# A change to a kernel

A Trainium2 kernel in raw Bass. Each change is traced through the code before it is run; then its result is given, and at the end why.

## The inputs

From the reference program:

~~~python
kernel_name = 'mk_xattn_ffn_d2_seqx_r4_d4caa7'
~~~

The reference program's inputs, by name, type and shape:

~~~text
x: float32 [32, 112, 256]
ctx_1024: float32 [32, 375, 256]
L0_xattn_Wk: float32 [256, 256]
L0_xattn_Wv: float32 [256, 256]
L0_xattn_bv: float32 [256]
L0_xattn_Wq: float32 [256, 256]
L0_xattn_bq: float32 [256]
L0_xattn_Wo: float32 [256, 256]
L0_xattn_bo: float32 [256]
L0_ffn_gate_kernel: float32 [256, 16]
L0_ffn_gate_bias: float32 [16]
L0_ffn_w_gate: float32 [16, 256, 128]
L0_ffn_w_up: float32 [16, 256, 128]
L0_ffn_w_down: float32 [16, 128, 256]
L0_ffn_sw_gate: float32 [256, 256]
L0_ffn_sw_up: float32 [256, 256]
L0_ffn_sw_down: float32 [256, 256]
L1_xattn_Wq: float32 [256, 256]
L1_xattn_bq: float32 [256]
L1_xattn_Wk: float32 [256, 256]
L1_xattn_bk: float32 [256]
L1_xattn_Wv: float32 [256, 256]
L1_xattn_bv: float32 [256]
L1_xattn_Wo: float32 [256, 256]
L1_xattn_bo: float32 [256]
L1_ffn_ew: float32 [6, 3]
L1_ffn_act_w: float32 [6]
L1_ffn_We: float32 [20, 256, 256]
L1_ffn_be: float32 [20, 256]
L1_ffn_Wq: float32 [6, 256, 256]
L1_ffn_Wk: float32 [6, 256, 256]
L1_ffn_Wv: float32 [6, 256, 256]
L1_ffn_Wo: float32 [6, 256, 256]
L1_ffn_ln_g: float32 [256]
L1_ffn_ln_b: float32 [256]
~~~

## The kernel

This version passes the check below. Parts that the changes do not touch are left out, as marked.

~~~python
from contextlib import ExitStack
import concourse.bass as bass
import numpy as np
from concourse import mybir
ALU = mybir.AluOpType
ACT = mybir.ActivationFunctionType
AX = mybir.AxisListType.X
F32 = mybir.dt.float32
F32R = mybir.dt.float32r
BF16 = mybir.dt.bfloat16
I32 = mybir.dt.int32
P = 128
B, S, D = 32, 112, 256
SC = 375
NT, CT = 3, 125
NB = 4
T = NB * S
G = B // NB
DC = D // P
E, M = 16, 128
NG, GE = 4, 4
XH, XD = 16, 16
NODES, PREV = 6, 5
FH, FD = 8, 32
STRIPS = 4
L0_EPS, DAG_EPS = 1e-5, 1e-6
MASKED = -1e30
DAG = []
_at = 0
for _c in range(NODES):
    _n = min(_c + 1, PREV)
    DAG.append(((_c - 1, _at + _n - 1), (_c - _n, _at), (_c - _n + _n // 2, _at + _n // 2)))
    _at += _n
HB = NB // 2
TH = HB * S
WINDOWS = 2 * (NODES + 1)
LAST = WINDOWS
def window_sets(w):
    batches = range(w % 2 * HB, w % 2 * HB + HB)
    return [(c, b, par) for c in range(DC) for b in batches for par in range(2 if w < 2 else 1)]
SETS, _n = [], 0
for _w in range(WINDOWS):
    SETS.append([(_n + i, *s) for i, s in enumerate(window_sets(_w))])
    _n += len(SETS[-1])
def lag(w):
    return 3 if w < 2 else 2
def steps(w):
    return len(SETS[w]) + lag(w)
def pieces(w):
    if w == 0:
        return {1: [("out", LAST)], 3: [("keys", 0)], 5: [("turn", 0)], 7: [("queries", 0)],
                8: [("values", 0), ("values_end", 0)], 9: [("final", LAST - 1)], 10: [("final", LAST)]}
    if w == 1:
        return {2: [("out", 1)], 7: [("turn", 1)], 8: [("edge", 1), ("keys", 1)], 9: [("queries", 1)],
                10: [("values", 1), ("values_end", 1)]}
    if w == 2:
        return {1: [("out", 2)], 4: [("turn", 2)],
                5: [(name, 2) for name in ("edge", "keys", "queries", "values", "values_end")]}
    if w < WINDOWS - 1:
        return {0: [("keys", w)], 2: [("out", w)], 3: [("edge", w)], 4: [("values", w), ("queries", w)],
                5: [("values_end", w)]}
    return {0: [("keys", -1)], 2: [("out", w)], 3: [("turn", -1)], 4: [("queries", -1)],
            5: [("values", -1), ("values_end", -1)]}
NORM_X3 = {1: ((1, 3), (1, 4), (1, 5), (1, 6), (1, 7)), 2: ((2, 2), (2, 3), (2, 3), (2, 3), (2, 4))}
NORM_FROM, NORM_STEPS = 3, 9
FINAL_DONE = NORM_FROM + (NORM_STEPS - 1) // 2
NORMS = {1: 0, 2: HB, "final": 2 * HB, -1: 2 * HB + NB}
SHARED_KEYS = (1, 2)
ORDER = [piece for w in range(WINDOWS) for i in range(steps(w)) for piece in pieces(w).get(i, [])]
BANK_ORDER = [piece for piece in ORDER if piece[0] != "values_end"]
NODE_OUTS = [r for name, r in ORDER if name == "out" and r > 2]
def rows(ap):
    return ap.rearrange("(c p) n -> p c n", p=P)
def build(nc, a, out):
    with ExitStack() as ctx:
        def sb(name, shape, dt=F32):
            return ctx.enter_context(nc.sbuf_tensor(name, shape, dt))
        def sem(name):
            return ctx.enter_context(nc.semaphore(name))
        bank = [ctx.enter_context(nc.psum_tensor(f"bank{i}", [P, 512], F32)) for i in range(8)]
        x2_dram = nc.dram_tensor("x2_scratch", [B * S, D], F32, kind="Internal").ap()
# ... lines 82 to 84 left out
        with ExitStack() as phase1_only:
            def sb_r(name, shape):
                return phase1_only.enter_context(nc.sbuf_tensor(name, shape, F32R))
# ... lines 88 to 98 left out
        earlier = sb("earlier", [S, E * E])
# ... lines 100 to 115 left out
        ARENA = 33800
        arena = sb("arena", [P, ARENA])
        at = [0]
        def cut(*shape):
            n = int(np.prod(shape))
            v = arena[:, at[0]:at[0] + n]
            at[0] += n
            assert at[0] <= ARENA, at[0]
            names = "abcd"[:len(shape)]
            if len(shape) == 1:
                return v
            return v.rearrange(f"p ({' '.join(names)}) -> p {' '.join(names)}", **dict(zip(names, shape)))
        score0 = cut(DC, D)
        value0 = cut(DC, D)
        gatek = cut(DC, E)
        w_gate = cut(E + 2, DC, M)
        w_up = cut(E + 2, DC, M)
        w_down = cut(E + 2, D)
        tiles_at = at[0]
        ARENA_PHASE0 = 28 * DC * D
        at[0] = ARENA - ARENA_PHASE0
        wk0, wq0, wv0, wo0 = cut(DC, D), cut(DC, D), cut(DC, D), cut(DC, D)
        weT = cut(2 * NODES, DC, D)
        wkv = cut(2 * NODES, DC, D)
        at[0] = tiles_at
        xg, xnext = cut(NB, D), cut(NB, D)
        assert at[0] <= ARENA - ARENA_PHASE0
        xn, x1, xb = cut(NB, D), cut(NB, D), cut(NB, D)
        xnT, qT = cut(DC, T), cut(DC, T)
        ctxg, ctxT = cut(NB, NT, D), cut(DC, NB * SC)
        shared_at = at[0]
        pr0 = cut(NB, SC)
        oT = cut(DC, T)
        pT0 = cut(2, NT * S)
        at[0] = shared_at
        sig, choice = cut(NB, E), cut(NB, E)
        pmax, padd = cut(NB * NG, 2), cut(NB * NG, 2)
        gscore = cut(NB * NG)
        gless, glink = cut(NB, NG * NG), cut(NB, NG * NG)
        grank, gback = cut(NB, NG), cut(NB, NG)
        rank, back = cut(NB, E), cut(NB, E)
        comb, csum = cut(NB, E), cut(NB)
        less = cut(NB, E * E)
        th, inter = cut(2, T), cut(2, T)
        h1, h2 = cut(2, T), cut(2, T)
        at[0] = 0
        yg, x3 = cut(NB, D), cut(NB, D)
        cT = cut(DC, T)
        node = [cut(DC, T) for _ in range(NODES + 1)]
        keys = cut(DC, NB, STRIPS, S)
        qhT = cut(2, DC, T)
        aT = cut(DC, T)
        vx = cut(2, NB, D)
        vv = cut(NB, D)
        SLOTS = 3
        pr, pn = cut(SLOTS, STRIPS * S), cut(SLOTS, STRIPS * S)
        pT = cut(SLOTS, STRIPS * S)
        ynT = cut(DC, T)
        yn = cut(NB, D)
        res, yf = cut(NB, D), cut(NB, D)
        ident_h = cut(S // 2).bitcast(BF16)
        causal_h = cut(STRIPS * S // 2).bitcast(BF16)
        stats = sb("stats", [S, NB, 6])
        mv = sb("mv", [S, NB, 2])
        rs_v, rs_y, rs_t = sb("rs_v", [S, NB]), sb("rs_y", [S, NB]), sb("rs_t", [S, NB])
        RING = 8
        nmax, nbias = sb("nmax", [S, RING, NB]), sb("nbias", [S, RING, NB])
        rsum, rinv = sb("rsum", [S, RING, NB]), sb("rinv", [S, RING, NB])
        attn_loaded = sem("attn_loaded")
        fuse_loaded = sem("fuse_loaded")
        fused = sem("fused")
        fused_copied = sem("fused_copied")
        loaded = sem("loaded")
        inputs_used = sem("inputs_used")
        vec = sem("vec")
        norm_ready = sem("norm_ready")
        turned = sem("turned")
        xnT_ready = sem("xnT_ready")
        q_ps, q_ready = sem("q_ps"), sem("q_ready")
        s_ps, max_ready = sem("s_ps"), sem("max_ready")
        exp_done = sem("exp_done")
        t_ps, t_copied = sem("t_ps"), sem("t_copied")
        o_ps, o_ready = sem("o_ps"), sem("o_ready")
        out_ps = sem("out_ps")
        bias_added = sem("bias_added")
        logit_ps, sig_ready = sem("logit_ps"), sem("sig_ready")
        comb_ready, combT_ps, combT_ready = sem("comb_ready"), sem("combT_ps"), sem("combT_ready")
        gu_ps, th_ready = sem("gu_ps"), sem("th_ready")
        gu_hi, gu_lo = sem("gu_hi"), sem("gu_lo")
        dn_hi, dn_lo = sem("dn_hi"), sem("dn_lo")
        in_hi, in_lo = sem("in_hi"), sem("in_lo")
        x_hi, x_lo = sem("x_hi"), sem("x_lo")
        h1_done, h2_done = sem("h1_done"), sem("h2_done")
        cb_ps, inter_ready, down_ps = sem("cb_ps"), sem("inter_ready"), sem("down_ps")
        k_ps, k_ready = sem("k_ps"), sem("k_ready")
        v_ps, v_ready = sem("v_ps"), sem("v_ready")
        k_shared = sem("k_shared")
        e_ps, e_ready = sem("e_ps"), sem("e_ready")
        rinv_ready, normed = sem("rinv_ready"), sem("normed")
        x3_ready, node_ready = sem("x3_ready"), sem("node_ready")
        fin_ps, fin_ready = sem("fin_ps"), sem("fin_ready")
        zeroed = sem("zeroed")
        scaled = sem("scaled")
        result = sem("result")
        x_loaded = sem("x_loaded")
        x1_free = sem("x1_free")
        wo_loaded, edge_q_loaded = sem("wo_loaded"), sem("edge_q_loaded")
        rest_loaded = sem("rest_loaded")
        stored = sem("stored")
        go_pe, go_act, go_dve, go_pool = sem("go_pe"), sem("go_act"), sem("go_dve"), sem("go_pool")
        counts = {}
        block = ctx.enter_context(nc.Block())
        PROJECTION_BANKS = (4, 5, 7)
        def projection_bank(name, r):
            return bank[PROJECTION_BANKS[BANK_ORDER.index((name, r)) % 3]]
        def nth(name, r, alone):
            return 1 if alone else [q for what, q in ORDER if what == name].index(r) + 1
        def nth_node(r, alone):
            return 1 if alone else NODE_OUTS.index(r) + 1
        @block.sync
        def _(sp):
            def release(*engines):
                sp.sem_clear(range(attn_loaded.num, x1_free.num + 1))
                for s in engines or (go_pe, go_act, go_dve, go_pool):
                    sp.sem_inc(s, 1)
            def load(dst, src, done):
                counts[done.name] = counts.get(done.name, 0) + 16
                sp.dma_start(dst, src).then_inc(done, 16)
            def to_all(dst, src):
                load(dst, src.partition_broadcast(dst.shape[0]), attn_loaded)
# ... lines 246 to 274 left out
            for c in range(DC):
                chunk = slice(c * P, (c + 1) * P)
                load(w_gate[:, 2:, c], a["L0_ffn_w_gate"][:, chunk, :].rearrange("e p m -> p e m"), rest_loaded)
                load(w_up[:, 2:, c], a["L0_ffn_w_up"][:, chunk, :].rearrange("e p m -> p e m"), rest_loaded)
# ... lines 279 to 282 left out
            load(x_wq[:], rows(a["L1_xattn_WqT"]), rest_loaded)
            load(x_wk[:], rows(a["L1_xattn_WkT"]), rest_loaded)
            load(x_wv[:], rows(a["L1_xattn_WvT"]), rest_loaded)
            load(x_wo[:], rows(a["L1_xattn_WoT"]), rest_loaded)
            def load_x(g):
                sp.dma_start(xg[0:S], a["x"][bass.ds(g * T, T), :].rearrange("(b s) d -> s b d", s=S)).then_inc(x_loaded, 16)
            def load_context(g):
                for b in range(NB):
                    sp.dma_start(ctxg[0:CT, b], a["ctx"][bass.ds((g * NB + b) * SC, SC), :].rearrange(
                        "(t p) d -> p t d", p=CT)).then_inc(loaded, 16)
                sp.dma_start(ctxT[:], a["ctxT"][:, bass.ds(g * NB * SC, NB * SC)].rearrange(
                    "(c p) s -> p c s", p=P)).then_inc(loaded, 16)
            def wait_stored():
                sp.wait_ge(stored, 16)
                sp.sem_clear(stored)
            LOADS = 16 * (1 + NB)
            sp.wait_ge(result, 1)
            release(go_pe, go_act, go_pool)
            load_context(0)
            sp.wait_ge(loaded, LOADS)
            sp.wait_ge(q_ready, DC)
            sp.wait_ge(bias_added, 1)
            sp.wait_ge(rest_loaded, counts[rest_loaded.name])
            release()
            def group1(g, first, last):
                if last:
                    sp.sem_inc(x_loaded, 16)
                else:
                    load_x(g + 1)
                if not first:
                    wait_stored()
                sp.sem_inc(x1_free, 1)
                if not last:
                    sp.wait_ge(inputs_used, 1)
                    load_context(g + 1)
                sp.wait_ge(bias_added, 1)
                sp.wait_ge(result, 2)
                sp.dma_start(x2_dram[bass.ds(g * T, T), :].rearrange("(b s) d -> s b d", s=S), x1[0:S]).then_inc(stored, 16)
                if not last:
                    sp.wait_ge(loaded, LOADS)
                    release()
            group1(0, True, False)
            with sp.Fori(1, G - 1) as g:
                group1(g, False, False)
            group1(G - 1, False, True)
            wait_stored()
            def load_group2(g):
                sp.dma_start(yg[0:S], x2_dram[bass.ds(g * T, T), :].rearrange("(b s) d -> s b d", s=S)).then_inc(loaded, 16)
                for c in range(DC):
                    sp.dma_start(cT[:, c].rearrange("p (b s) -> p b s", b=NB),
                                 a["ctxT"][c * P:(c + 1) * P, bass.ds(g * NB * SC, NB * SC)].rearrange(
                                     "p (b s) -> p b s", b=NB)[:, :, 0:S]).then_inc(loaded, 16)
            release()
            LOADS2 = 16 * (1 + DC)
            load_group2(0)
            for i in range(NODES):
                sp.dma_start(f_wo[:, i], rows(a["L1_ffn_Wo"][i])).then_inc(wo_loaded, 16)
            for i in range(NODES):
                sp.dma_start(f_edge[:, i], rows(a["L1_ffn_We"][DAG[i][0][1]])).then_inc(edge_q_loaded, 16)
                sp.dma_start(f_wq[:, i], rows(a["L1_ffn_Wq"][i])).then_inc(edge_q_loaded, 16)
            sp.wait_ge(zeroed, 2)
            for s in (k_ready, v_ready, q_ready):
                sp.wait_ge(s, 1)
            release()
            def store_group2(g):
                sp.wait_ge(result, 1)
                sp.dma_start(out[bass.ds(g * T, T), :].rearrange("(b s) d -> s b d", s=S), yf[0:S]).then_inc(stored, 16)
                wait_stored()
            def group2(g, first, last):
                sp.wait_ge(inputs_used, 1)
                if last:
                    sp.sem_inc(loaded, LOADS2)
                else:
                    load_group2(g + 1)
                if first:
                    sp.wait_ge(result, 1)
                else:
                    store_group2(g - 1)
                for s, name in ((k_ready, "keys"), (v_ready, "values"), (q_ready, "queries")):
                    sp.wait_ge(s, nth(name, -1, False))
                sp.wait_ge(o_ready, WINDOWS)
                release()
            group2(0, True, False)
            with sp.Fori(1, G - 1) as g:
                group2(g, False, False)
            group2(G - 1, False, True)
            store_group2(G - 1)
        @block.tensor
        def _(pe):
            mm = nc.tensor.matmul
            pe.wait_ge(attn_loaded, counts[attn_loaded.name])
            jobs = [(wq0, wk0), (wv0, wo0)] + [(weT[:, i], wkv[:, i]) for i in range(2 * NODES)]
            for i, (lhsT, rhs) in enumerate(jobs):
# ... lines 376 to 379 left out
                for o in range(DC):
                    for c in range(DC):
                        last = mm(bank[i % 8][:, o * D:(o + 1) * D], lhsT[:, c, o * P:(o + 1) * P], rhs[:, c, :],
                                  start=(c == 0), stop=(c == DC - 1))
                last.then_inc(fused, 1)
            i = len(jobs)
            pe.wait_ge(fused_copied, i - 7)
            for o in range(DC):
                for c in range(DC):
                    mm(bank[i % 8][:, o:o + 1], wk0[:, c, o * P:(o + 1) * P], raw_bq0[:, c:c + 1],
                       start=(c == 0), stop=(c == DC - 1))
            for k in range(2 * NODES):
                for o in range(DC):
                    for c in range(DC):
                        last = mm(bank[i % 8][:, 2 + 2 * k + o:3 + 2 * k + o], wkv[:, k, c, o * P:(o + 1) * P],
                                  be_in[:, 1 + k // NODES, k % NODES, c:c + 1], start=(c == 0), stop=(c == DC - 1))
            last.then_inc(fused, 1)
            i += 1
            pe.wait_ge(fused_copied, i - 7)
            for c in range(DC):
                last = mm(bank[i % 8][0:S, 0:D], raw_bv0[:, c:c + 1].to_broadcast([P, S]), wo0[:, c, :],
                          start=(c == 0), stop=(c == DC - 1))
            last.then_inc(fused, 1)
            def go():
                pe.wait_ge(go_pe, 1)
                pe.sem_clear(go_pe)
            def project(bank0, w, xT, done):
                for o in range(DC):
                    for c in range(DC):
                        last = mm(bank[bank0 + o][:, 0:T], w[:, c, o * P:(o + 1) * P], xT[:, c, :],
                                  start=(c == 0), stop=(c == DC - 1))
                    last.then_inc(done, 1)
            def next_queries(bank0, alone=False):
                for b in range(NB):
                    if not alone:
                        pe.wait_ge(norm_ready, b + 1)
                    for c in range(DC):
                        col = c * TH + b % HB * S
                        last = nc.tensor.transpose(bank[bank0 + b // HB][:, col:col + S], xnext[0:S, b, c * P:(c + 1) * P],
                                                   ident[0:S, 0:S])
                    if b % HB == HB - 1:
                        last.then_inc(turned, 1)
                pe.wait_ge(xnT_ready, 2)
                project(bank0 + 2, score0, xnT, q_ps)
            go()
            next_queries(4, alone=True)
            with pe.Fori(0, G):
                go()
                for b in range(NB):
                    for c in range(DC):
                        last = mm(bank[4 + b][0:S, 0:SC], qT[:, c, b * S:(b + 1) * S],
                                  ctxT[:, c, b * SC:(b + 1) * SC], start=(c == 0), stop=(c == DC - 1))
                    last.then_inc(s_ps, 1)
                for i in range(NB + 1):
# ... lines 434 to 441 left out
                    if i >= 1:
                        b = i - 1
                        pe.wait_ge(t_copied, b + 1)
                        for c in range(DC):
                            for t in range(NT):
                                col = c * TH + b % HB * S
                                last = mm(bank[2 + b // HB][:, col:col + S], ctxg[0:CT, b, t, c * P:(c + 1) * P],
                                          pT0[0:CT, b % 2, t * S:(t + 1) * S], start=(t == 0), stop=(t == NT - 1))
                        last.then_inc(o_ps, 1)
                for b in range(NB):
                    pe.wait_ge(o_ready, b // HB + 1)
                    for c in range(DC):
                        last = mm(bank[b // 2][0:S, (b % 2) * D:(b % 2 + 1) * D], oT[:, c, b * S:(b + 1) * S],
                                  value0[:, c, :], start=(c == 0), stop=(c == DC - 1))
                    if b % 2:
# ... lines 457 to 467 left out
                for b in range(NB):
                    pe.wait_ge(xnT_ready, 2 + b // HB + 1)
                    for c in range(DC):
                        last = mm(bank[2][0:S, b * E:(b + 1) * E], xnT[:, c, b * S:(b + 1) * S], gatek[:, c, :],
                                  start=(c == 0), stop=(c == DC - 1))
                last.then_inc(logit_ps, 1)
                def down(k):
                    pe.wait_ge(dn_lo, k + 1)
                    pe.wait_ge(in_lo, k + 1)
                    for b in range(NB):
                        for i, (hl, whl) in enumerate(((0, 0), (0, 1), (1, 0))):
                            last = mm(bank[b // 2][0:S, (b % 2) * D:(b % 2 + 1) * D],
                                      inr[:, k % 2, hl, b * S:(b + 1) * S], w_dn[:, k % 2, whl, :],
                                      start=(k == 0 and b % 2 == 0 and i == 0), stop=(k == E + 1 and i == 2),
                                      skip_group_check=True)
                    last.then_inc(down_ps, 1)
                pe.wait_ge(x_lo, 2)
                for k in range(E + 4):
                    if k < E + 2:
# ... lines 487 to 489 left out
                        for w, bk in ((0, 4), (1, 6)):
                            for c in range(DC):
                                for i, (hl, xhl) in enumerate(((0, 0), (0, 1), (1, 0))):
                                    last = mm(bank[bk + k % 2][:, 0:T], w_gu[:, k % 2, w, c, hl, :], xr[:, c, xhl, :],
                                              start=(c == 0 and i == 0), stop=(c == DC - 1 and i == 2))
                        last.then_inc(gu_ps, 1)
# ... lines 496 to 502 left out
                    if 2 <= k - 1 < E + 2:
# ... lines 504 to 506 left out
                        for hl in range(2):
                            last = mm(bank[2 + (k - 1) % 2][:, 0:T], ident_e[:, k - 3:k - 2].to_broadcast([E, P]),
                                      combr[:, hl, :], start=(hl == 0), stop=(hl == 1))
                        last.then_inc(cb_ps, 1)
# ... lines 511 to 513 left out
            def next_bank(name, r, s, n):
                if len(readouts) >= 3:
                    pe.wait_ge(*readouts[-3])
                readouts.append((s, n))
                return projection_bank(name, r)
            def project_half(bk, w, xT, h, done):
                for o in range(DC):
                    for i in range(DC):
                        last = mm(bk[:, o * TH:(o + 1) * TH], w[:, i, o * P:(o + 1) * P], xT[:, i, h * TH:(h + 1) * TH],
                                  start=(i == 0), stop=(i == DC - 1))
                last.then_inc(done, 1)
            def project_batch(bk, xT, w, h, b):
                for i in range(DC):
                    last = mm(bk[0:S, b * D:(b + 1) * D], xT[:, i, h * TH + b * S:h * TH + (b + 1) * S], w[:, i, :],
                              start=(i == 0), stop=(i == DC - 1))
                return last
            def piece(name, r, alone=False):
                h = 1 - r % 2
                c = (r - 1) // 2
                n = nth(name, r, alone)
                if name == "keys":
                    bk = next_bank(name, r, k_ready, n)
                    w, src = (x_wk, cT) if r <= 0 else (f_kk[:, c], node[DAG[c][1][0] + 1])
# ... lines 537 to 558 left out
                    if r <= 0:
                        pe.wait_ge(xnT_ready, nth("turn", r, alone))
                        project_half(bk, x_wq, ynT, h, q_ps)
                    else:
                        pe.wait_ge(e_ready, nth("edge", r, alone))
                        project_half(bk, f_wq[:, c], node[c + 1], h, q_ps)
                elif name == "edge":
                    bk = next_bank(name, r, e_ready, n)
                    if r <= 2:
                        pe.wait_ge(xnT_ready, nth("turn", r, alone))
                    else:
                        pe.wait_ge(node_ready, nth_node(r, alone))
                    project_half(bk, f_edge[:, c], node[c], h, e_ps)
                elif name == "out":
                    if r < LAST:
                        pe.wait_ge(o_ready, r)
                    if r <= 2:
                        bk = next_bank(name, r, x3_ready, r)
                        for b in range(HB):
                            last = project_batch(bk, aT, x_wo, h, b)
                        last.then_inc(out_ps, 1)
                    else:
                        bk = next_bank(name, r, node_ready, nth_node(r, alone))
                        project_half(bk, f_wo[:, c - 1], aT, h, out_ps)
                elif name == "final":
                    bk = next_bank(name, r, fin_ready, r - LAST + 2)
                    if r == LAST:
                        pe.wait_ge(node_ready, 1)
                    for b in range(HB):
                        for i in range(DC):
                            last = nc.tensor.transpose(bk[0:S, b * D + i * P:b * D + (i + 1) * P],
                                                       node[NODES][:, i, h * TH + b * S:h * TH + (b + 1) * S], ident[:, :])
                    last.then_inc(fin_ps, 1)
            def scores(w, n, c, b, par):
                if n >= 3:
                    pe.wait_ge(exp_done, n - 2)
                last = mm(bank[n % 3][0:S, 0:T], qhT[:, par, c, b * S:(b + 1) * S],
                          keys[:, c, b].rearrange("p j s -> p (j s)"), start=True, stop=(w >= 2))
                if w < 2:
                    last = mm(bank[n % 3][0:S, 0:T], ident_h[0:S],
                              causal_h[0:S], start=False, stop=True)
                last.then_inc(s_ps, 1)
            def turn_probs(n):
                pe.wait_ge(normed, n + 1)
                if n:
                    pe.wait_ge(t_copied, n)
                for j in range(STRIPS):
                    last = nc.tensor.transpose(bank[3][0:S, j * S:(j + 1) * S],
                                               pn[0:S, n % SLOTS, j * S:(j + 1) * S], ident[0:S, 0:S])
                last.then_inc(t_ps, 1)
            def weigh(w, n, c, b, par):
                pe.wait_ge(t_copied, n + 1)
                for j in range(STRIPS):
                    col = c * P + 32 * j
                    last = mm(bank[6][32 * j:32 * j + 32, c * TH + b % HB * S:c * TH + (b % HB + 1) * S],
                              vx[0:S, par, b, col:col + 32] if w < 2 else vv[0:S, b, col:col + 32],
                              pT[0:S, n % SLOTS, j * S:(j + 1) * S], start=(par == 0), stop=(par == 1 or w >= 2))
                last.then_inc(o_ps, 1)
            go()
            pe.wait_ge(loaded, 16 * (1 + DC))
            for name in ("keys", "values", "values_end", "turn", "queries"):
                if name == "values":
                    pe.wait_ge(k_ready, 1)
                readouts.clear()
                piece(name, -1, alone=True)
            pe.wait_ge(wo_loaded, 16 * NODES)
            with pe.Fori(0, G):
                readouts.clear()
                go()
                for w in range(WINDOWS):
                    sets = SETS[w]
                    if w == 1:
                        pe.wait_ge(edge_q_loaded, 32 * NODES)
                    if w:
# ... lines 633 to 656 left out
            readouts.clear()
            piece("final", LAST - 1, alone=True)
            piece("out", LAST, alone=True)
            piece("final", LAST, alone=True)
        @block.scalar
        def _(act):
            def go():
                act.wait_ge(go_act, 1)
                act.sem_clear(go_act)
            def halves(bk):
                return bk[:, 0:T].rearrange("p (c s) -> p c s", c=DC)
            def take_turned(k, dst, bank0):
                for h in range(2):
                    act.wait_ge(turned, 2 * k + h + 1)
                    nc.scalar.activation(dst[:, :, h * TH:(h + 1) * TH], halves(bank[bank0 + h]),
                                         ACT.Identity).then_inc(xnT_ready, 1)
            def split_gu(k):
                for i, w in enumerate((w_gate, w_up)):
                    last = nc.scalar.activation(w_gu[:, k % 2, i, :, 0, :], w[:, k], ACT.Identity)
                last.then_inc(gu_hi, 1)
            def split_inter(k):
                if k < 2:
                    act.wait_ge(h2_done, k + 1)
                else:
                    act.wait_ge(inter_ready, k - 1)
                    act.wait_ge(down_ps, k - 1)
                nc.scalar.activation(inr[:, k % 2, 0, :], inter[:, k % 2, :], ACT.Identity).then_inc(in_hi, 1)
            def take_next_queries():
                take_turned(0, xnT, 4)
                for o in range(DC):
                    act.wait_ge(q_ps, o + 1)
                    nc.scalar.activation(qT[:, o, :], bank[6 + o][:, 0:T], ACT.Identity,
                                         bias=bq0[:, o:o + 1]).then_inc(q_ready, 1)
            go()
            take_next_queries()
            with act.Fori(0, G):
# ... lines 693 to 695 left out
                for b in range(NB):
                    act.wait_ge(max_ready, b + 1)
                    nc.scalar.activation(pr0[0:S, b, :], bank[4 + b][0:S, 0:SC], ACT.Exp, bias=nbias[:, 0, b:b + 1],
                                         scale=float(D) ** -0.5, accum_out=rsum[:, 0, b:b + 1]).then_inc(exp_done, 1)
                for h in range(2):
# ... lines 701 to 723 left out
            def take_keys(r, strips, alone=False):
                h, c = 1 - r % 2, (r - 1) // 2
                bk = projection_bank("keys", r)
                act.wait_ge(k_ps, nth("keys", r, alone))
                for j, o in [(j, o) for j in strips for o in range(DC)]:
                    p = slice(32 * j, 32 * j + 32)
                    last = nc.scalar.activation(
                        keys[p, o, h * HB:(h + 1) * HB, j, :], bk[p, o * TH:(o + 1) * TH].rearrange("p (b s) -> p b s", b=HB),
                        ACT.Identity, bias=bk1[p, o:o + 1] if r <= 0 else be_kv[p, 0, c, o:o + 1],
                        scale=1.0 if r <= 0 else ewc[p, c, 1:2])
                if strips[-1] == STRIPS - 1 or r in SHARED_KEYS:
                    last.then_inc(k_ready, 1)
            def take_values(r):
                h, c = 1 - r % 2, (r - 1) // 2
                act.wait_ge(v_ps, nth("values", r, False))
                nc.scalar.activation(vv[0:S, h * HB:(h + 1) * HB, :],
                                     projection_bank("values", r)[0:S, :].rearrange("p (b d) -> p b d", b=HB),
                                     ACT.Identity, scale=ewc[0:S, c, 2:3]).then_inc(v_ready, 1)
            def take_final(r):
                h = 1 - r % 2
                act.wait_ge(fin_ps, r - LAST + 2)
                nc.scalar.activation(yf[0:S, h * HB:(h + 1) * HB, :],
                                     projection_bank("final", r)[0:S, :].rearrange("p (b d) -> p b d", b=HB),
                                     ACT.Identity).then_inc(fin_ready, 1)
            def take_queries(r, alone=False):
                h = 1 - r % 2
                bk = projection_bank("queries", r)
                act.wait_ge(q_ps, nth("queries", r, alone))
                for o in range(DC):
                    for par in range(2):
                        last = nc.scalar.activation(qhT[:, par, o, h * TH:(h + 1) * TH], bk[:, o * TH:(o + 1) * TH],
                                                    ACT.Identity, scale=half_mask[:, par:par + 1],
                                                    bias=bq1_half[:, par, o:o + 1])
                last.then_inc(q_ready, 1)
            go()
            act.wait_ge(zeroed, 1)
            take_keys(-1, range(STRIPS), alone=True)
            take_queries(-1, alone=True)
            with act.Fori(0, G):
                go()
                for w in range(WINDOWS):
                    for i in range(steps(w) + 1):
                        if i < len(SETS[w]):
                            n = SETS[w][i][0]
                            act.wait_ge(max_ready, n + 1)
                            if n >= SLOTS:
                                act.wait_ge(normed, n - SLOTS + 1)
                            for j in range(STRIPS):
                                last = nc.scalar.activation(
                                    pr[0:S, n % SLOTS, j * S:(j + 1) * S], bank[n % 3][0:S, j * S:(j + 1) * S], ACT.Exp,
# ... lines 774 to 792 left out
        def _(dve):
            V = nc.vector
            chain = [0]
            def link(ins):
                chain[0] += 1
                ins.then_inc(vec, 1)
                dve.wait_ge(vec, chain[0])
            def go():
                dve.wait_ge(go_dve, 1)
                dve.sem_clear(go_dve)
                chain[0] = normalized[0] = 0
            normalized = [0]
            def norm_stats(src, batches=None):
                n = src.shape[1]
                if normalized[0] and batches is None:
                    dve.wait_ge(norm_ready, normalized[0])
                for b in batches or range(n):
                    last = V.bn_stats(stats[:, b, :], src[0:S, b, :])
                link(last)
                if batches is None:
                    norm_means(n)
            def norm_means(n):
                for b in range(n):
                    last = V.bn_aggr(mv[:, b, :], stats[:, b, :])
                link(last)
            def norm_guess(eps, n):
                v, y = rs_v[:, 0:n], rs_y[:, 0:n]
                link(V.tensor_scalar(v, mv[:, 0:n, 1], eps, None, ALU.add))
                link(V.tensor_single_scalar(y.bitcast(I32), v.bitcast(I32), 1, ALU.arith_shift_right))
                link(V.tensor_scalar(y.bitcast(I32), y.bitcast(I32), -1.0, float(0x5F3759DF), ALU.mult, ALU.add))
            def norm_newton(n):
                v, y, t = rs_v[:, 0:n], rs_y[:, 0:n], rs_t[:, 0:n]
                link(V.tensor_tensor(t, v, y, ALU.mult))
                link(V.scalar_tensor_tensor(t, t, -0.5, y, ALU.mult, ALU.mult))
                link(V.scalar_tensor_tensor(y, t, 1.5, y, ALU.add, ALU.mult))
            def norm_rsqrt(eps, n):
                norm_guess(eps, n)
                for _ in range(3):
                    norm_newton(n)
            def norm_apply(dst, src, batches=None):
                batches = batches or range(src.shape[1])
                for b in batches:
                    V.tensor_scalar(dst[0:S, b, :], src[0:S, b, :], mv[:, b, 0:1], rs_y[:, b:b + 1],
                                    ALU.subtract, ALU.mult).then_inc(norm_ready, 1)
                normalized[0] += len(batches)
# ... lines 838 to 850 left out
            def layernorm(dst, src, eps):
                norm_stats(src)
                norm_rsqrt(eps, src.shape[1])
                norm_apply(dst, src)
# ... lines 855 to 873 left out
            dve.wait_ge(fused, i + 2)
            V.tensor_tensor(bias0[:], bank[(i + 1) % 8][0:S, 0:D], bias0[:], ALU.add).then_inc(result, 1)
            s64 = choice[0:S]
            def compare(v, n, less_):
                L = less_[0:S].rearrange("p b (i j) -> p b i j", i=n)
                for b in range(NB):
                    last = V.tensor_tensor(L[:, b], v[:, b, :].unsqueeze(1).to_broadcast([S, n, n]),
                                           v[:, b, :].unsqueeze(2).to_broadcast([S, n, n]), ALU.is_ge)
                link(last)
                e_ = earlier[:].rearrange("p (i j) -> p i j", i=E)[:, 0:n, 0:n]
                for b in range(NB):
                    last = V.tensor_tensor(L[:, b], L[:, b], e_, ALU.mult)
                link(last)
            def ranks(n, less_, rank_, back_):
                L = less_[0:S].rearrange("p b (i j) -> p b i j", i=n)
                V.tensor_reduce(rank_[0:S], L, axis=AX, op=ALU.add)
                link(V.tensor_reduce(back_[0:S], L.rearrange("p b i j -> p b j i"), axis=AX, op=ALU.add))
                link(V.tensor_tensor(rank_[0:S], rank_[0:S], back_[0:S], ALU.subtract))
                link(V.tensor_tensor(rank_[0:S], rank_[0:S],
                                     later_n[:, E - n:E].unsqueeze(1).to_broadcast([S, NB, n]), ALU.add))
# ... lines 894 to 907 left out
            def compare_experts():
                compare(s64, E, less)
            def route_experts():
                ranks(E, less, rank, back)
                link(V.scalar_tensor_tensor(comb[0:S], rank[0:S], 3.5, s64, ALU.is_lt, ALU.mult))
                link(V.tensor_reduce(csum[0:S], comb[0:S], axis=AX, op=ALU.add))
                link(V.tensor_scalar(csum[0:S], csum[0:S], 1e-20, None, ALU.add))
                link(V.reciprocal(csum[0:S], csum[0:S]))
                V.scalar_tensor_tensor(comb[0:S], comb[0:S], 2.5, csum[0:S].unsqueeze(2).to_broadcast([S, NB, E]),
                                       ALU.mult, ALU.mult).then_inc(comb_ready, 1)
            with dve.Fori(0, G):
# ... lines 919 to 954 left out
                def hidden(k):
                    dve.wait_ge(th_ready, k + 1)
                    if k >= 2:
                        dve.wait_ge(h2_done, k - 1)
                    V.scalar_tensor_tensor(h1[:, k % 2, :], th[:, k % 2, :], 1.0, bank[4 + k % 2][:, 0:T],
                                           ALU.add, ALU.mult).then_inc(h1_done, 1)
                    dve.wait_ge(h1_done, k + 1)
                    if k >= 4:
                        dve.wait_ge(inter_ready, k - 3)
                    V.scalar_tensor_tensor((inter if k < 2 else h2)[:, k % 2, :], h1[:, k % 2, :], 0.5,
                                           bank[6 + k % 2][:, 0:T], ALU.mult, ALU.mult).then_inc(h2_done, 1)
                def combine(k):
                    dve.wait_ge(h2_done, k + 1)
                    dve.wait_ge(cb_ps, k - 1)
                    dve.wait_ge(in_lo, k - 1)
                    V.tensor_tensor(inter[:, k % 2, :], h2[:, k % 2, :], bank[2 + k % 2][:, 0:T], ALU.mult).then_inc(inter_ready, 1)
# ... lines 971 to 983 left out
                for h in range(2):
                    V.tensor_tensor(x1[0:S, 2 * h:2 * h + 2, :], bank[h][0:S, :].rearrange("p (b d) -> p b d", b=2),
                                    x1[0:S, 2 * h:2 * h + 2, :], ALU.add).then_inc(result, 1)
            def evacuate(name, r, alone=False):
                h = 1 - r % 2
# ... lines 989 to 1012 left out
                elif name == "queries" and r >= 1:
                    dve.wait_ge(q_ps, nth(name, r, alone))
                    V.tensor_scalar(qhT[:, 0, :, cols], by_chunk, float(FD) ** -0.5, None, ALU.mult).then_inc(q_ready, 1)
                elif name == "edge":
                    dve.wait_ge(e_ps, r)
# ... lines 1018 to 1031 left out
            def take_output(r):
                h, c = 1 - r % 2, (r - 1) // 2
                dve.wait_ge(o_ps, SETS[r - 1][-1][0] + 1)
                for o in range(DC):
                    bias = bv1[:, o:o + 1] if r <= 2 else be_kv[:, 1, c - 1, o:o + 1]
                    last = V.tensor_scalar(aT[:, o, h * TH:(h + 1) * TH], bank[6][:, o * TH:(o + 1) * TH], bias, None,
                                           ALU.add)
                last.then_inc(o_ready, 1)
            def copy_probs(n):
                dve.wait_ge(t_ps, n + 1)
                if n >= SLOTS:
                    dve.wait_ge(o_ps, n - SLOTS + 1)
                V.tensor_copy(pT[0:S, n % SLOTS, :], bank[3][0:S, 0:T]).then_inc(t_copied, 1)
            def invert_sums(n):
                dve.wait_ge(exp_done, n + 1)
                if n >= RING:
                    dve.wait_ge(normed, n - RING + 1)
                V.reciprocal(rinv[:, n % RING, :], rsum[:, n % RING, :]).then_inc(rinv_ready, 1)
            def norm_step(at):
                for r, when in NORM_X3.items():
# ... lines 1052 to 1063 left out
            def norm_slot(slot):
                if slot == 0:
                    dve.wait_ge(fin_ready, 2)
                if slot == NORM_STEPS:
                    dve.wait_ge(loaded, 16 * (1 + DC))
                if 0 <= slot < NORM_STEPS:
                    norm_part(yf, yf, DAG_EPS, slot)
                elif NORM_STEPS <= slot < 2 * NORM_STEPS:
                    norm_part(yn, yg, L0_EPS, slot - NORM_STEPS)
# ... lines 1073 to 1078 left out
            with dve.Fori(0, G):
                go()
                for w in range(WINDOWS):
                    for i in range(steps(w) + 1):
# ... lines 1083 to 1093 left out
                        if i < len(SETS[w]):
                            n = SETS[w][i][0]
                            dve.wait_ge(s_ps, n + 1)
                            V.tensor_reduce(nbias[:, n % RING, :], bank[n % 3][0:S, 0:T].rearrange(
                                "p (j s) -> p j s", j=STRIPS), axis=AX, op=ALU.max, negate=True).then_inc(max_ready, 1)
                        if i == 1 and w:
                            take_output(w)
# ... lines 1101 to 1117 left out
        def _(pool):
            def go():
                pool.wait_ge(go_pool, 1)
                pool.sem_clear(go_pool)
            def rows_add(dst, src, bias, done):
                nc.gpsimd.tensor_tensor(dst[0:S], src[0:S], bias[:].unsqueeze(1).to_broadcast([S, NB, D]),
                                        ALU.add).then_inc(done, 1)
            go()
            rows_add(xb, xg, bias0, bias_added)
            def low_gu(k):
                pool.wait_ge(gu_hi, k + 1)
                for i, w in enumerate((w_gate, w_up)):
                    last = nc.gpsimd.tensor_tensor(w_gu[:, k % 2, i, :, 1, :], w[:, k], w_gu[:, k % 2, i, :, 0, :],
                                                   ALU.subtract)
                last.then_inc(gu_lo, 1)
            def low_inter(k):
                pool.wait_ge(in_hi, k + 1)
                nc.gpsimd.tensor_tensor(inr[:, k % 2, 1, :], inter[:, k % 2, :], inr[:, k % 2, 0, :],
                                        ALU.subtract).then_inc(in_lo, 1)
# ... lines 1137 to 1161 left out
            def finish(normalized):
                pool.wait_ge(norm_ready, normalized)
                nc.gpsimd.tensor_tensor(yf[0:S], yf[0:S], ln_g[:].unsqueeze(1).to_broadcast([S, NB, D]),
                                        ALU.mult).then_inc(scaled, 1)
                pool.wait_ge(scaled, 1)
                nc.gpsimd.tensor_tensor(yf[0:S], yf[0:S], res[0:S], ALU.add).then_inc(result, 1)
            with pool.Fori(0, G):
                go()
                rows_add(x3, yg, bo1, bias_added)
                for w in range(WINDOWS):
                    for n, *_ in SETS[w]:
# ... lines 1173 to 1175 left out
                        nc.gpsimd.tensor_tensor(
                            pn[0:S, n % SLOTS, :].rearrange("p (j s) -> p j s", j=STRIPS),
                            pr[0:S, n % SLOTS, :].rearrange("p (j s) -> p j s", j=STRIPS),
                            rinv[:, n % RING, :].unsqueeze(2).to_broadcast([S, STRIPS, S]), ALU.mult).then_inc(normed, 1)
                    if w == FINAL_DONE:
                        finish(NORMS["final"] + NB)
                    if w == 8:
                        pool.wait_ge(x3_ready, 2)
                        pool.wait_ge(result, 1)
                        rows_add(res, x3, ln_b, bias_added)
            go()
            finish(NB)
def kernel(**inputs):
# ... lines 1189 to 1191 left out
    def t(w):
        return np.swapaxes(w, -1, -2)
    def col(b):
        return t(b.reshape(*b.shape[:-1], DC, P))
# ... lines 1196 to 1216 left out
    aps = {k: nc.dram_tensor(f"in_{k}", v.shape, mybir.dt.from_np(v.dtype), kind="ExternalInput").ap()
           for k, v in arrays.items()}
    out = nc.dram_tensor("out", (B * S, D), F32, kind="ExternalOutput").ap()
# ... lines 1220 to 1223 left out
~~~

## The check

Each version is built for the chip and then run in the instruction-level simulator with its race detector on. The run must end, and the outputs must be finite and agree with the reference within bounds. A version can fail by a data race, a semaphore race, a deadlock, NaN or inf, wrong values, a read of memory that it has not written, or a refusal by the build. The simulator fills memory that was never written with NaN and refuses most reads of bytes that still belong to an earlier tile.

## Change 1, to the kernel above

~~~diff
--- before.py
+++ after.py
@@ -592,8 +592,10 @@
             def scores(w, n, c, b, par):
                 if n >= 3:
                     pe.wait_ge(exp_done, n - 2)
-                last = mm(bank[n % 3][0:S, 0:T], qhT[:, par, c, b * S:(b + 1) * S],
-                          keys[:, c, b].rearrange("p j s -> p (j s)"), start=True, stop=(w >= 2))
+                for j in range(STRIPS):
+                    p = slice(32 * j, 32 * j + 32)
+                    last = mm(bank[n % 3][0:S, j * S:(j + 1) * S], qhT[p, par, c, b * S:(b + 1) * S],
+                              keys[p, c, b, j, :], start=True, stop=(w >= 2), skip_group_check=True)
                 if w < 2:
                     last = mm(bank[n % 3][0:S, 0:T], ident_h[0:S],
                               causal_h[0:S], start=False, stop=True)
~~~

### Trace

1. The diff has one hunk, in `scores` on the tensor queue.
   - One K=128 matmul into `bank[n % 3][0:S, 0:T]` (448 columns) becomes four K=32 matmuls.
   - Matmul j reads `qhT[32j:32j+32, par, c, b*S:(b+1)*S]` and `keys[32j:32j+32, c, b, j, :]`, and writes columns j*112..j*112+111 of the same bank.
   - All four carry `start=True, stop=(w >= 2), skip_group_check=True`.
   - The mask matmul for `w < 2`, the `exp_done` wait and the `s_ps` increment are unchanged.

2. Shapes. The stationary slice is [32, 112], the moving slice [32, 112] and the output [112, 112]. Four outputs cover 0..447 of 512 columns, inside one 2 KiB bank. Operand starts are partitions 0, 32, 64 and 96, both operands of each matmul share a start, and both are F32. Nothing here is illegal.

3. Do four K=32 products equal the old K=128 product? `take_keys` writes `keys[p, o, ..., j, :]` only with `p = slice(32 * j, 32 * j + 32)`, and `act.wait_ge(zeroed, 1)` precedes the first keys. The old matmul therefore relied on zeros off the diagonal blocks; the new one reads only the blocks that `take_keys` writes. Dropping the zero rows changes nothing mathematically, so the products agree strip by strip.

4. Semaphores. Only the final `last` gets `last.then_inc(s_ps, 1)`, so each set still adds one. For n=0, 1, 2 there is no wait; n=3 waits `exp_done >= 1` before reusing bank 0; the last set waits n-2 likewise. DVE's `dve.wait_ge(s_ps, n + 1)` sees the same count. Matmuls complete in program order, so the increment on the last covers the earlier ones. No count moves.

5. Are the four writes safe beside each other? They come from four row groups and land in the same bank and the same output quadrants. The Trainium skill's PSUM page states that TensorE writes from different row tiles of one tiling mode into one bank × quadrant raise a collision on silicon, and no wait stands between them. That is a hardware hazard. The printed code does not settle whether the simulator's detector models collisions inside one queue; the addresses themselves are disjoint.

6. What do the written bits do for `w < 2`? Take n=0, bank 0, output partitions 0..111, which touch all four quadrants. By the Trainium skill's PSUM page, a first-flag matmul clears the bits of the whole 2 KiB bank on the quadrants it writes, leaving data, then sets those of its own columns.
   - j=0: bits set on 0..111.
   - j=1: all cleared, bits set on 112..223.
   - j=2: all cleared, bits set on 224..335.
   - j=3: all cleared, bits set on 336..447.
   After the loop the score data is in all 448 columns, but only 336..447 have bits set.

7. Then `mm(bank[n % 3][0:S, 0:T], ident_h[0:S], causal_h[0:S], start=False, stop=True)` runs. On columns 336..447 it adds the mask. On 0..335 the bits are clear, so it overwrites: the scores of strips 0, 1 and 2 are replaced by the mask alone. Before the change, one start set bits on all 448 columns, so the mask added everywhere.

8. Does this reach the output? In windows 0 and 1 every set has `w < 2`, 8 sets per window: two chunks, two batches, two parities. The row maximum and Exp read the bank, so strips 0..2 become softmax over a causal mask with equal scores, uniform over the visible positions. The results are finite; the diagonal stays visible, so sums are at least one. `weigh` uses these probabilities into `aT`, and `out` pieces 1 and 2 feed x3 and every node. Three of four heads per set lose their query-key dependence, in every group of the `Fori`.

9. Windows 2 to 13. There is no mask matmul; each strip is written once with start, and clearing bits leaves the earlier strips' data alone. The values are right, so the damage is confined to the first attention.

10. Could the group check refuse the mask matmul, which lacks `skip_group_check`? Its rule is not visible here, so this stays open and carries little weight.

11. Ranking. Unless the group check refuses the mask matmul, the overwrite of strips 0..2 in windows 0 and 1 is certain on every schedule, gives finite numbers and alters the attention broadly. The row-tile collision of step 5 is the rival and would be reported earlier if the detector models it. Forecast: finite but wrong values.

Verdict before the run: it gives wrong values (chance of passing: 4 in 100).

### Result

The version failed with a data race.

~~~text
PsumBankConflict: PSUM bank conflict (core 0): PE WRITE(bank0) and the earlier PE WRITE(bank0) both use PSUM bank 0, partitions 0-31, and nothing orders them: the earlier instruction is PE instruction #4523 and engine PE is only synchronized with PE instructions through #4522. PSUM collision: two Tensor Engine matmuls from different row tiles (stationary operands at SBUF partitions 0 and 32, tiling mode 32x128) write the same PSUM bank quadrant (partitions 0-111 and 0-111) without ordering. The PE array runs different row tiles of one tiling mode concurrently; on trn2 this is NRT error 1004 (PSUM_COLLISION) at 4 or more fp32 columns per matmul and silently wrong sums at 1-2 columns.
Prior Instruction I-1223 :  PE Matmult out=[dt.float32@bank0_set:[[512, 112], [1, 112]]] in=[dt.float32@arena_set+9216:[[33800, 32], [1, 112]], dt.float32@arena_set+12800:[[33800, 32], [1, 112]]] start_tensor_calc=True stop_tensor_calc=False tile_size=(32, 128) tile_position=(0, 0) 
Current Instruction I-1224 :  PE Matmult out=[dt.float32@bank0_set+112:[[512, 112], [1, 112]]] in=[dt.float32@arena_set+1090928:[[33800, 32], [1, 112]], dt.float32@arena_set+1094400:[[33800, 32], [1, 112]]] start_tensor_calc=True stop_tensor_calc=False tile_size=(32, 128) tile_position=(32, 0) 
~~~

## Trying a fix

Step 5 found it: PE #4523, I-1224 (row tile 32), follows I-1223 (row tile 0) into bank0 without a completion wait. The four strips need waits between them. Steps 6 and 7 hold as well: the starts must not discard strips 0 to 2 under the mask.

~~~diff
--- before.py
+++ after.py
@@ -194,4 +194,5 @@
         q_ps, q_ready = sem("q_ps"), sem("q_ready")
         s_ps, max_ready = sem("s_ps"), sem("max_ready")
+        strip_ps = sem("strip_ps")
         exp_done = sem("exp_done")
         t_ps, t_copied = sem("t_ps"), sem("t_copied")
@@ -593,11 +594,14 @@
                 if n >= 3:
                     pe.wait_ge(exp_done, n - 2)
+                if w < 2:
+                    mm(bank[n % 3][0:S, 0:T], ident_h[0:S],
+                       causal_h[0:S], start=True, stop=True)
                 for j in range(STRIPS):
                     p = slice(32 * j, 32 * j + 32)
                     last = mm(bank[n % 3][0:S, j * S:(j + 1) * S], qhT[p, par, c, b * S:(b + 1) * S],
-                              keys[p, c, b, j, :], start=True, stop=(w >= 2), skip_group_check=True)
-                if w < 2:
-                    last = mm(bank[n % 3][0:S, 0:T], ident_h[0:S],
-                              causal_h[0:S], start=False, stop=True)
+                              keys[p, c, b, j, :], start=(w >= 2 and j == 0), stop=True, skip_group_check=True)
+                    if j < STRIPS - 1:
+                        last.then_inc(strip_ps, 1)
+                        pe.wait_ge(strip_ps, (STRIPS - 1) * n + j + 1)
                 last.then_inc(s_ps, 1)
             def turn_probs(n):
~~~

Each strip now waits for the previous one, so no two row tiles write bank0 together. The new semaphore lies inside the cleared range and reaches 192 per group. With the mask first, every strip adds to it; without a mask, one start clears the bank and the later strips overwrite. The remaining risk is how the detector treats the full-height mask matmul beside strip 0, which starts at the same partition. Chance of passing: 85 in 100.

The patched version passed the check.

The patched version passed, in the simulator and not on a chip. The waits cure the collision; the mask-first order, not tested alone, keeps strips 0 to 2. Given up is any overlap of the four row tiles; separate banks would keep it, but banks 0 to 7 all have uses in this phase. The try's "PE #4523, I-1224" is false: the message gives #4523 to the earlier instruction, I-1223.

## Why change 1 failed

The deciding rule is in the message and in the Trainium skill's PSUM page: TensorE writes from different row tiles of one tiling mode may not meet unordered in one bank × quadrant, and queue order does not separate them. Before the change, one matmul over all 128 partitions wrote the scores, so there were no separate row tiles.

A chip would be harmed. The skill page records error 1004 at 4 or more fp32 columns per matmul, and each strip has 112. This kernel was not run on a chip.

The trace in hindsight. Step 5 found the hazard but left open whether the detector models collisions inside one queue, and step 11 ranked it second. The run reports it as a data race, in set n=0, long before any output is compared.

Step 4's completion order protects the `s_ps` count, not the bank. Step 2's "Nothing here is illegal" rested on shapes, the bank's size, operand starts and dtype, and did not ask whether different row tiles share a bank. Step 9's conclusion that "the damage is confined to the first attention" is false: its account of the written bits holds for windows 2 to 13, but the same four row tiles share a bank there too, so the values are not assured.

The second fault, of steps 6 to 8, follows from the written-bit rule, but its effect was never run: the first run stopped at the collision. The patched version removes both faults together. With the mask first and started, the strips of windows 0 and 1 add to it. In the later windows only strip 0 starts, and the other strips find their bits clear and overwrite.

To carry over. When a matmul is split along K into slices at different 32-partition starts, or two matmuls use different row tiles for any other reason, check whether they run in one tiling mode and write the same PSUM bank and quadrants with no wait or explicit drain between; disjoint columns and a shared tensor queue do not protect them.
